# A change to a kernel

A Trainium2 kernel in raw Bass. Each change is traced through the code before it is run; then its result is given, and at the end why.

## The inputs

From the reference program:

~~~python
kernel_name = 'mk_seq_postln_d2_jaxref_r8_ea76f7'
~~~

The reference program's inputs, by name, type and shape:

~~~text
L0_attn_inputs: float32 [4, 512, 128]
L0_attn_ln_gamma: float32 [128]
L0_attn_ln_beta: float32 [128]
L0_attn_Wq: float32 [16, 16]
L0_attn_bq: float32 [16]
L0_attn_Wk: float32 [16, 16]
L0_attn_bk: float32 [16]
L0_attn_Wv: float32 [16, 16]
L0_attn_bv: float32 [16]
L0_attn_Wp: float32 [16, 16]
L0_attn_u_bias: float32 [8, 16]
L0_attn_v_bias: float32 [8, 16]
L0_attn_Wo: float32 [128, 128]
L0_attn_bo: float32 [128]
L0_ffn_rms_w: float32 [128]
L0_ffn_gate_w: float32 [8, 128]
L0_ffn_W1: float32 [8, 128, 512]
L0_ffn_b1: float32 [8, 512]
L0_ffn_W2: float32 [8, 512, 128]
L0_ffn_b2: float32 [8, 128]
L1_attn_W_in: float32 [128, 512]
L1_attn_b_in: float32 [512]
L1_attn_conv_w: float32 [256, 1, 3]
L1_attn_conv_b: float32 [256]
L1_attn_Wa: float32 [256, 256]
L1_attn_ba: float32 [256]
L1_attn_Wb: float32 [256, 256]
L1_attn_bb: float32 [256]
L1_attn_Wc: float32 [256, 256]
L1_attn_bc: float32 [256]
L1_attn_Wo: float32 [256, 128]
L1_attn_bo: float32 [128]
L1_attn_gamma: float32 [128]
L1_attn_beta: float32 [128]
L1_ffn_router_w: float32 [128, 14]
L1_ffn_w1: float32 [14, 128, 256]
L1_ffn_b1: float32 [14, 256]
L1_ffn_w2: float32 [14, 256, 128]
L1_ffn_b2: float32 [14, 128]
~~~

## The kernel

This version passes the check below. Parts that the changes do not touch are left out, as marked.

~~~python
from contextlib import ExitStack
import numpy as np
import concourse.bass as bass
from concourse import mybir
from concourse.alu_op_type import AluOpType as ALU
F32 = mybir.dt.float32
I32 = mybir.dt.int32
U32 = mybir.dt.uint32
ACT = mybir.ActivationFunctionType
AX = mybir.AxisListType
P = 128
B, S, D = 4, 512, 128
TB = S // P
NTOK = B * TB
H, DH = 8, 16
HG = 4
# ... lines 17 to 20 left out
INNER = 256
NC = INNER // P
RING = 3
HP = 32
# ... lines 25 to 53 left out
COL_B, WIDE_B = columns(FIELDS_E)
COL_R, WIDE_R = columns(FIELDS_R)
def plan_attention():
    jobs, plan = [], []
# ... lines 58 to 95 left out
    for b in range(B):
# ... lines 97 to 105 left out
        at(base + 31, ("job", "logits", b))
        at(base + 32, ("job", "rank", b))
        at(base + 33, ("scatter", b))
    plan += [("score", 0), ("exp", 0, 0), ("exp", 0, 1), ("score", 1)]
    for s in range(STEPS + 2 * per + 2):
        if s < STEPS:
            plan.append(("turn", s, 0))
        if TB <= s < STEPS + TB:
            plan.append(("values", s // TB - 1, s % TB))
            if (s // TB - 1) % 2 == 1 and s % TB == TB - 1:
                plan.append(("ctx", (s // TB - 1) // 2))
        if s < STEPS:
            plan.append(("turn", s, 1))
        if s + 1 < STEPS:
            plan += [("exp", s + 1, 0), ("exp", s + 1, 1)]
        for e in later.pop(s, []):
            put(e)
        if s + 2 < STEPS:
            plan.append(("score", s + 2))
    assert not later, later
    return jobs, plan
def plan_after_experts(l, steps_of=lambda b: [("normed", b)]):
    plan = [("sum", 0)]
    for b in range(1, B + 1):
        if b < B:
            plan.append(("sum", b))
# ... lines 132 to 158 stand in the diff
    power = {e: k + 1 for k, e in enumerate(e for e in plan if e[0] in ("stats", "post", "rms"))}
    variance = {e: k + 1 for k, e in enumerate(e for e in plan if e[0] in ("stats", "post"))}
    middle = plan_recurrence()
    final = plan_after_experts(1)
# ... lines 163 to 169 stand in the diff
    out_view = out.rearrange("b (t p) d -> p (b t) d", p=P)
    with ExitStack() as ctx:
        def sb(name, shape, dt=F32):
            return ctx.enter_context(nc.sbuf_tensor(name, shape, dt))
        def sem(name):
            return ctx.enter_context(nc.semaphore(name))
        banks = ctx.enter_context(nc.psum_tensor("banks", [P, 8, 512], F32))
        bank = [banks[:, i, :] for i in range(8)]
        ca = sb("ca", [P, WIDE_A])
        cb = sb("cb", [P, WIDE_B])
        def A(name, rows=slice(None)):
            at, w = COL_A[name]
            return ca[rows, at:at + w]
        def C(name, a=0, n=None, rows=slice(None)):
            at, w = COL_B[name]
            return cb[rows, at + a:at + a + (w - a if n is None else n)]
        QW = S + 1
# ... lines 187 to 195 left out
            return v
        ka, kb, qb, qa = by_batch(S), by_batch(S), by_batch(S), by_batch(QW)
        wp1 = arena1[:, 0:E1 * WW1]
        wbuf = arena1[:, E1 * WW1:E1 * WW1 + RING * WW].rearrange("p (r w) -> p r w", r=RING)
# ... lines 200 to 207 stand in the diff
        att = arena2[:, E0 * WW0:E0 * WW0 + ATT2]
        arena3 = sb("arena3", [P, 2 * 2 * TB * S])
        probT = arena3[:, :].rearrange("p (r j t q) -> p r j t q", r=2, j=HG, t=TB)
        cr2 = arena3[:, 0:WIDE_R]
        def R(name, a=0, n=None, rows=slice(None)):
            at, w = COL_R[name]
            return cr2[rows, at + a:at + a + (w - a if n is None else n)]
        xa = sb("xa", [P, NTOK, D])
        xbw = sb("xb", [P, NTOK, DW])
        xcw = sb("xc", [P, NTOK, DW])
        xb, xc = xbw[:, :, 0:D], xcw[:, :, 0:D]
        z = sb("z", [P, TB, D])
        xnT = sb("xnT", [P, QW])
# ... lines 221 to 229 left out
        t2 = sb("t2", [P, S])
        t3 = sb("t3", [P, S])
        work = sb("work", [P, 4 * S])
        prob = work[:, :].rearrange("p (r k) -> p r k", r=4)
        hT = work[:, 0:RING * F0].rearrange("p (r f) -> p r f", r=RING)
# ... lines 235 to 240 stand in the diff
        wqT = t3[:, 0:P]
        sel = t2[:, 0:HG * DH]
        wo = sb("wo", [P, D])
# ... lines 244 to 253 left out
        xnT2 = sb("xnT2", [P, S])
        zeros = sb("zeros", [P, DW])
        lg = sb("lg", [P, NTOK * E1])
# ... lines 257 to 259 left out
        own_flat, upto_flat, run = (sb(n, [P, E1 * each]) for n in ("own", "upto_tile", "run"))
# ... lines 261 to 269 left out
        xTs = t2[:, 0:RING * P].rearrange("p (r q) -> p r q", r=RING)
        rec_at = [0]
        def rec(*dims):
            n = int(np.prod(dims))
            v = arena2[:, rec_at[0]:rec_at[0] + n]
# ... lines 275 to 288 stand in the diff
        s_ct = sem("s_ct")
        s_cb = sem("s_cb")
        s_w0 = sem("s_w0")
# ... lines 292 to 305 left out
        s_v = sem("s_v")
# ... lines 307 to 325 left out
        s_cr = sem("s_cr")
# ... lines 327 to 330 left out
        s_gath = [[sem(f"s_gath{l}_{b}") for b in range(B)] for l in range(2)]
        s_xload = [[sem(f"s_xload{l}_{r}") for r in range(RING)] for l in range(2)]
        s_ystore = [[sem(f"s_ystore{l}_{r}") for r in range(RING)] for l in range(2)]
        s_xT = [sem(f"s_xT{l}") for l in range(2)]
        s_xTs = [sem(f"s_xTs{l}") for l in range(2)]
        s_wb = [sem(f"s_wb{l}") for l in range(2)]
        s_h = [sem(f"s_h{l}") for l in range(2)]
        s_act = [sem(f"s_act{l}") for l in range(2)]
# ... lines 339 to 344 stand in the diff
        s_rpe = sem("s_rpe")
        s_rsg = sem("s_rsg")
        s_conv = sem("s_conv")
        s_rs = sem("s_rs")
        s_uf = sem("s_uf")
        s_u = sem("s_u")
        s_rg = sem("s_rg")
        s_ract = sem("s_ract")
        s_bu = sem("s_bu")
        s_scan = sem("s_scan")
        s_cy = sem("s_cy")
        s_ro = sem("s_ro")
# ... lines 357 to 360 left out
        DA, PT, CTX, JOB = bank[4], bank[5], bank[6], bank[7]
# ... lines 362 to 365 left out
        early = {"pem": PT, "wqT": bank[4], "fold": CTX, "bias": PT, "zT": JOB, "k": bank[2], "t1": bank[3], "t2": bank[0], "corr": bank[1]}
        n_early = 9
        job_bank = [early[j[0]] if k < n_early else JOB for k, j in enumerate(jobs)]
# ... lines 369 to 378 left out
        def _(eng):
# ... lines 380 to 383 left out
            eng.dma_start(cb[:, :], cb_in[:, 0:WIDE_B]).then_inc(s_cb, 16)
# ... lines 385 to 423 left out
        def _(eng):
# ... lines 425 to 441 left out
            def scatter(l, b, rows_from):
# ... lines 443 to 447 left out
            for e in plan:
# ... lines 449 to 491 left out
                elif kind == "delta":
# ... lines 493 to 497 left out
                    eng.tensor_tensor(delta[:, i, :, :], A("ident").unsqueeze(1).broadcast_to([P, HG, P]),
                                      corr[:, b % 2, i, g * HG:(g + 1) * HG].unsqueeze(2).broadcast_to([P, HG, P]),
                                      ALU.mult).then_inc(s_delta, 1)
                elif kind == "post":
# ... lines 502 to 504 left out
                    eng.tensor_scalar(dev[:, 0, :], mv[:, 1, :, 1], 1.0, 1e-5, ALU.mult, ALU.add).then_inc(s_gstep, 1)
# ... lines 506 to 511 left out
                elif kind == "rms":
                    eng.wait_ge(s_pow, power[("post", b)])
                    eng.tensor_tensor(rstd[:, 3, :], dev[:, 0, :], rstd[:, 1, :], ALU.mult).then_inc(s_gstep, 1)
                    steps[0] += 1
                    eng.wait_ge(s_gstep, steps[0])
                    eng.tensor_tensor(rstd[:, 3, :], rstd[:, 3, :], rstd[:, 2, :], ALU.mult).then_inc(s_pow, 1)
                elif kind == "post2" and b < B - 1:
                    eng.wait_ge(s_pow, power[("post", b)])
                    for t in range(TB):
                        eng.tensor_scalar(xb[:, b * TB + t, :], xb[:, b * TB + t, :], mv[:, 1, t, 0:1],
                                          rstd[:, 1, t:t + 1], ALU.subtract, ALU.mult).then_inc(s_x1, 1)
            nvar = len(variance)
            def results(l, nt):
                def tokens(m, r, turn):
                    eng.wait_ge(s_xload[l][r], 16 * (turn + 1))
                    eng.tensor_copy(back[:, m:m + 1], xt[:, r, D:DW].bitcast(I32)).then_inc(s_back[l], 1)
                def store(m, r):
                    eng.wait_ge(s_yb[l], m + 1)
                    eng.wait_ge(s_back[l], m + 1)
                    eng.indirect_dma_start(ys[l][:, :], bass.IndirectOffsetOnAxis(ap=back[:, m:m + 1], axis=0),
                                           yb[:, r, :], None, bounds_check=B * S - 1, oob_is_err=False)\
# ... lines 533 to 542 left out
            def both_deviations(b):
                tiles = slice(b * TB, (b + 1) * TB)
                eng.wait_ge(s_var, nvar + place_of[(0, "sum", b)])
                eng.wait_ge(s_gstep, steps[0])
                eng.tensor_scalar(rstda[:, 0, tiles], mva[:, 0, tiles, 1], 1.0, 1e-5, ALU.mult, ALU.add).then_inc(s_gstep, 1)
                eng.tensor_scalar(rstda[:, 1, tiles], mva[:, 0, tiles, 1], 1.0 + 1e-5, 1e-10, ALU.mult, ALU.add)\
                   .then_inc(s_gstep, 1)
                steps[0] += 2
                eng.wait_ge(s_gstep, steps[0])
# ... lines 552 to 558 stand in the diff
                elif kind == "sum":
                    both_deviations(b)
                elif kind == "out":
                    deviations(0, kind, b, 0)
                elif kind == "u":
                    for c in range(NC):
# ... lines 565 to 581 stand in the diff
                    deviations(1, kind, b, 0)
        @block.scalar
        def _(eng):
            for kind, *w in plan:
                if kind == "exp":
# ... lines 587 to 591 left out
                    eng.activation(prob[:, r, :], bank[r], ACT.Exp, bias=nmax[:, s % 2, jj:jj + 1]).then_inc(s_exp, 1)
                elif kind == "turn":
                    s, jj = w
                    _, _, v, i, j0 = place_of_step(s)
# ... lines 596 to 598 left out
                    eng.activation(probT[:, v % 2, j0 + jj, :, i % 2 * P:(i % 2 + 1) * P], PT.rearrange("p (t q) -> p t q", t=TB),
                                   ACT.Copy).then_inc(s_pTs, 1)
                elif kind == "ctx":
# ... lines 602 to 605 left out
                    eng.activation(cxr, CTX, ACT.Copy).then_inc(s_cx, 1)
                elif kind == "job" and jobs[w[0]][0] in by_act:
# ... lines 608 to 610 left out
                    if name == "wqT":
                        eng.activation(wqT, job_bank[k][:, 0:P], ACT.Copy).then_inc(s_outa, 1)
                    elif name == "fold":
                        eng.activation(wo[:, :], bank[4][:, P:2 * P], ACT.Copy).then_inc(s_wo, 1)
                        eng.activation(wt[:, :], job_bank[k], ACT.Copy).then_inc(s_outa, 1)
                    elif name == "zT":
                        if b:
                            eng.wait_ge(s_job, number[("t2", b - 1, NG - 1)] + 1)
                        eng.activation(xnT[:, 0:S], job_bank[k], ACT.Identity, bias=A("beta"), scale=A("gamma"))\
                           .then_inc(s_outa, 1)
                    else:
                        if b:
                            eng.wait_ge(s_job, number[("out", b - 1)] + 1)
                        eng.activation(cxT, job_bank[k], ACT.Copy).then_inc(s_outa, 1)
            def router_exp(l, E):
                eng.wait_ge(s_pick[l], B)
                eng.activation(lg[:, 0:NTOK * E], lg[:, 0:NTOK * E], ACT.Exp).then_inc(s_rte, 1)
            def experts(l, nt, F, func):
                CH = F // P
                def tile(m, r, first):
# ... lines 631 to 633 left out
                    for c in range(CH):
                        eng.activation(hT[:, r, c * P:(c + 1) * P], bank[r][:, c * P:(c + 1) * P], func,
                                       bias=wbuf[:, r, 2 * F + c:2 * F + c + 1]).then_inc(s_act[l], 1)
                for m in range(2 * RING):
                    tile(m, m % RING, m < RING)
                with eng.Fori(2, nt // RING) as it:
                    for r in range(RING):
# ... lines 641 to 682 stand in the diff
        def _(eng):
            ident = A("ident")
            eng.wait_ge(s_ca, 16)
            def warm(n, into):
                for _ in range(n):
                    eng.matmul(into, ident, ca[:, 0:512], start=True, stop=True)
            def ranks(l, b, into):
                E = (E0, E1)[l]
# ... lines 691 to 693 left out
                mm = eng.matmul(into_te, C("ones"), upto_tile[:, 0:E, 0:TB].rearrange("p e t -> p t e"),
                                start=False, stop=True)
                if b == B - 1:
                    mm = eng.matmul(into[:, TB * E:(TB + 1) * E], C("ones"), upto_tile[:, 0:E, TB], start=True, stop=True)
                return mm
            used = {}
            for kind, *w in plan:
                if kind == "score":
                    s = w[0]
                    b, g, _, i, j0 = place_of_step(s)
# ... lines 704 to 717 left out
                    def diagonal(jj):
                        rows = slice(HP * (j0 + jj), HP * (j0 + jj + 1))
                        return eng.matmul(DA[:, jj * P:(jj + 1) * P], qa[rows, r, g, mine], ka[rows, r, g, mine],
                                          start=True, stop=True)
                    def before(jj):
                        rows = slice(HP * (j0 + jj), HP * (j0 + jj + 1))
# ... lines 724 to 726 left out
                    def behind(jj):
                        rows = slice(HP * (j0 + jj), HP * (j0 + jj + 1))
# ... lines 729 to 737 left out
                elif kind == "turn":
# ... lines 739 to 742 left out
                    for t in range(TB):
                        mm = eng.transpose(PT[:, t * P:(t + 1) * P], prob[:, 2 * (s % 2) + jj, t * P:(t + 1) * P], ident)
                    mm.then_inc(s_pT, 1)
                elif kind == "values":
# ... lines 747 to 754 left out
                    for j in range(HG):
                        h = g * HG + j
                        mm = eng.matmul(CTX[HP * j:HP * (j + 1), 2 * P * hh:2 * P * (hh + 1)],
# ... lines 758 to 760 left out
                elif kind == "job":
# ... lines 762 to 769 left out
                    if name == "pem":
                        mm = eng.matmul(bk[:, 0:H], A("wp"), A("pem"), start=True, stop=True)
                    elif name == "wqT":
# ... lines 773 to 776 left out
                        mm = eng.transpose(bk[:, 0:P], A("wq"), ident)
                    elif name == "fold":
                        eng.wait_ge(*after("wqT", 0))
                        for n, m in enumerate(("m1_0", "m2_0", "m1_1", "m2_1")):
                            mm = eng.matmul(bk[:, n * P:(n + 1) * P], wqT, A(m), start=True, stop=True)
                    elif name == "bias":
# ... lines 783 to 787 left out
                        mm = eng.matmul(bk[:, 4 + H:4 + 2 * H], colB, pm1[:, :], start=True, stop=True)
                    elif name == "zT":
                        eng.wait_ge(s_z, TB * (a[0] + 1))
                        for t in range(TB):
                            mm = eng.transpose(bk[:, t * P:(t + 1) * P], z[:, t, :], ident)
                    elif name == "k":
                        eng.wait_ge(*after("zT", a[0]))
                        mm = eng.matmul(bk, A(f"wk{a[1]}"), xnT[:, 0:S], start=True, stop=True)
                    elif name == "v":
                        eng.wait_ge(*after("zT", a[0]))
                        for t in range(TB):
                            mm = eng.matmul(bk[:, t * D:(t + 1) * D], xnT[:, t * P:(t + 1) * P],
                                            A("wv").rearrange("p (h d) -> p h d", h=H)[:, :, 0:DH],
                                            start=True, stop=True)
                    elif name in ("t1", "t2"):
# ... lines 803 to 806 left out
                        mm = eng.matmul(bk, wt[:, n * P:(n + 1) * P], xnT[:, 0:S], start=True, stop=True)
                    elif name == "corr":
# ... lines 809 to 811 left out
                        for t in range(TB):
                            mm = eng.matmul(bk[:, t * H:(t + 1) * H], xnT[:, t * P + 1:(t + 1) * P + 1],
                                            few[:, 4:4 + H], start=True, stop=True)
                    elif name == "ctxT":
                        eng.wait_ge(s_cx, a[0] + 1)
                        for t in range(TB):
                            mm = eng.transpose(bk[:, t * P:(t + 1) * P], cxr[:, t * P:(t + 1) * P], ident)
                    elif name == "cxT":
                        eng.wait_ge(*after("ctxT", NG * a[0] + NG - 1))
                        for t in range(TB):
                            mm = eng.transpose(bk[:, t * P:(t + 1) * P], cxq[:, t, :], ident)
                    elif name == "out":
                        eng.wait_ge(*after("cxT", a[0]))
                        eng.wait_ge(s_wo, 1)
                        for t in range(TB):
                            mm = eng.matmul(bk[:, t * D:(t + 1) * D], cxT[:, t * P:(t + 1) * P], wo[:, :],
                                            start=True, stop=True)
                    elif name == "xT":
                        eng.wait_ge(s_xn2, TB * (a[0] + 1))
                        for t in range(TB):
                            mm = eng.transpose(bk[:, t * P:(t + 1) * P], xc[:, a[0] * TB + t, :], ident)
                    elif name == "logits":
                        eng.wait_ge(*after("xT", a[0]))
                        eng.wait_ge(s_cb, 16)
                        for t in range(TB):
                            mm = eng.matmul(bk[:, t * E0:(t + 1) * E0], xnT2[:, t * P:(t + 1) * P], C("gate"),
                                            start=True, stop=True)
                    elif name == "rank":
                        mm = ranks(0, a[0], bk)
                    mm.then_inc(s_job, 1)
# ... lines 842 to 844 left out
            def experts(l, nt, F):
                CH = F // P
                def transpose(m, r, it):
# ... lines 848 to 850 left out
                    eng.transpose(bank[6][:, 0:P], xt[:, r, 0:D], ident).then_inc(s_xT[l], 1)
                def hidden(m, r, first):
# ... lines 853 to 856 left out
                    for c in range(CH):
                        mm = eng.matmul(bank[r][:, c * P:(c + 1) * P], wbuf[:, r, c * P:(c + 1) * P], xTs[:, r, :],
                                        start=True, stop=True)
                    mm.then_inc(s_h[l], 1)
                def result(m, r, first):
# ... lines 862 to 864 left out
                    for c in range(CH):
                        mm = eng.matmul(bank[3 + r][:, 0:D], hT[:, r, c * P:(c + 1) * P],
                                        wbuf[:, r, F + c * D:F + (c + 1) * D], start=(c == 0), stop=(c == CH - 1))
                    mm.then_inc(s_y[l], 1)
# ... lines 869 to 877 left out
                        hidden(it * RING + (r - 1), (r - 1) % RING, False)
                        result(it * RING + (r - 2), (r - 2) % RING, False)
                hidden(nt - 1, RING - 1, False)
# ... lines 881 to 924 stand in the diff
                    for t in range(TB):
                        mm = eng.transpose(bank[6][:, t * P:(t + 1) * P], xb[:, b * TB + t, :], ident)
                    mm.then_inc(s_turn, 1)
                elif kind == "logits":
                    eng.wait_ge(s_took, turn[("router", b)])
                    for t in range(TB):
                        mm = eng.matmul(bank[6][:, t * E1:(t + 1) * E1], xnT2[:, t * P:(t + 1) * P], R("router"),
                                        start=True, stop=True)
                    mm.then_inc(s_turn, 1)
                elif kind == "rank":
                    eng.wait_ge(s_took, turn[("logits", b)])
                    ranks(1, b, bank[6]).then_inc(s_turn, 1)
            experts(1, NT1, F1)
        @block.vector
        def _(eng):
            last = [None]
            tally = {}
            def count(s):
                tally[s.name] = tally.get(s.name, 0) + 1
                last[0] = (s, tally[s.name])
                return s
            def own():
                eng.wait_ge(*last[0])
# ... lines 948 to 957 left out
            def stats(rows, half_, sem_out):
                own()
                for t in range(TB):
                    eng.bn_stats(st[:, t, :], rows(t)).then_inc(count(s_v), 1)
# ... lines 962 to 969 left out
            def choose(l, b, logits, freed):
                E = (E0, E1)[l]
                N = TB * E
                K = (C, R)[l]
# ... lines 974 to 978 left out
                eng.tensor_reduce(top, by_tile(logits, E), AX.X, ALU.max).then_inc(count(s_v), 1)
# ... lines 980 to 983 left out
                eng.scalar_tensor_tensor(out=pick[:, 0:N], in0=part, scalar=0.0, in1=K(f"rev{l}", 0, N),
                                         op0=ALU.is_ge, op1=ALU.mult).then_inc(count(s_v), 1)
# ... lines 986 to 991 left out
                eng.tensor_tensor_scan(upto_flat[:, 0:E * each], run[:, 0:E * each], own_flat[:, 0:E * each], 0.0,
                                       ALU.mult, ALU.add).then_inc(count(s_pick[l]), 1)
            def put_in_place(l, b, found, freed):
                E = (E0, E1)[l]
# ... lines 996 to 1006 left out
            def tabulate(l, totals, nt, width):
                E = (E0, E1)[l]
# ... lines 1009 to 1014 left out
                held = t3[0:1, 0:nt * E].rearrange("p (m e) -> p m e", e=E)
# ... lines 1016 to 1050 left out
            for kind, *w in plan:
# ... lines 1052 to 1123 left out
                elif kind == "job" and jobs[w[0]][0] not in by_act:
# ... lines 1125 to 1173 left out
                    elif name == "ctxT":
                        b, g = divmod(a[0], NG)
                        rows = bk.rearrange("p (t j d) -> p t j d", t=TB, j=HG)
# ... lines 1177 to 1198 left out
            def experts(l, nt, F, width, wp):
# ... lines 1200 to 1205 left out
                def turned(m, r, first):
# ... lines 1207 to 1209 left out
                    eng.tensor_copy(xTs[:, r, :], bank[6][:, 0:P]).then_inc(s_xTs[l], 1)
                def result(m, r, turn, first):
                    eng.wait_ge(s_y[l], m + 1)
                    if not first:
                        eng.wait_ge(s_ystore[l][r], turn * 16)
                    eng.wait_ge(s_wb[l], m + 1)
                    eng.tensor_tensor(yb[:, r, :], bank[3 + r][:, 0:D], wbuf[:, r, 2 * F + F // P:width], ALU.add)\
# ... lines 1217 to 1231 left out
            def stats_of(rows, k, tiles):
                own()
                for t in tiles:
                    eng.bn_stats(sta[:, t, :], rows[:, t, :]).then_inc(count(s_v), 1)
# ... lines 1236 to 1238 left out
            def normed_of(dst, rows, k, tiles, sem_each, stat=0):
                own()
                for t in tiles:
                    eng.tensor_scalar(dst(t), rows[:, t, :], mva[:, stat, t, 0:1], rstda[:, k, t:t + 1],
                                      ALU.subtract, ALU.mult).then_inc(count(sem_each), 1)
            def returned(l, b, tiles):
                eng.wait_ge(s_gath[l][b], 16)
                own()
                for t in tiles:
                    eng.scalar_tensor_tensor(out=xc[:, t, :], in0=xa[:, t, :], scalar=sm[:, 4, t:t + 1],
                                             in1=xb[:, t, :], op0=ALU.mult, op1=ALU.add).then_inc(count(s_v), 1)
                stats_of(xc, 0, tiles)
            npow = len(power)
# ... lines 1252 to 1262 stand in the diff
                    returned(0, b, tiles)
                elif kind == "normed":
                    eng.wait_ge(s_pow, npow + place_of[(0, "sum", b)])
                    normed_of(lambda t: xb[:, t, :], xc, 0, tiles, s_v)
# ... lines 1267 to 1310 stand in the diff
                    eng.scalar_tensor_tensor(out=xb[:, b * TB:(b + 1) * TB, :], in0=xb[:, b * TB:(b + 1) * TB, :],
                                             scalar=2.0, in1=bank[7][:, :].rearrange("p (t d) -> p t d", t=TB),
                                             op0=ALU.mult, op1=ALU.add).then_inc(count(s_res), 1)
                    stats_of(xb, 0, tiles)
# ... lines 1315 to 1326 stand in the diff
                elif kind == "rank":
                    eng.wait_ge(s_turn, turn[(kind, b)])
                    put_in_place(1, b, bank[6], s_took)
            tabulate(1, bank[6][0:1, TB * E1:(TB + 1) * E1], NT1, WW1)
            gates(1, E1)
            experts(1, NT1, F1, WW1, wp1)
            for kind, b in final:
                tiles = range(b * TB, (b + 1) * TB)
                if kind == "sum":
                    returned(1, b, tiles)
                elif kind == "normed":
                    eng.wait_ge(s_pow, npow + place_of[(1, "sum", b)])
                    normed_of(lambda t: xc[:, t, :], xc, 0, tiles, s_fin)
def kernel(**inputs):
# ... lines 1341 to 1345 left out
    div = np.exp(np.arange(0, D, 2, dtype=f32) * f32(-np.log(10000.0) / D)).astype(np.float64)
# ... lines 1347 to 1419 left out
    def experts(w1, b1, w2, b2):
        E, _, F = w1.shape
# ... lines 1422 to 1434 left out
~~~

## The check

Each version is built for the chip and then run in the instruction-level simulator with its race detector on. The run must end, and the outputs must be finite and agree with the reference within bounds. A version can fail by a data race, a semaphore race, a deadlock, NaN or inf, wrong values, a read of memory that it has not written, or a refusal by the build. The simulator fills memory that was never written with NaN and refuses most reads of bytes that still belong to an earlier tile. The race detector takes semaphore waits and drains, with what follows from them, as order. Queue order serves between TensorE's matmuls and transposes, except in the row-tile case below; on another engine it does not order a compute instruction's write after an earlier compute instruction's read, whatever the distance. It also counts as data races, when nothing orders them, two engines on one PSUM bank and 32-partition quadrant, reads included; two matmuls from different row tiles of one tiling mode into one bank and quadrant; and two Pool instructions in which different Q7 cores both read or both write the same 16 partitions, the cores being counted from each operand's start partition. A wait on an engine's compute instruction covers its earlier compute instructions. Most reads of SBUF or PSUM bytes last written under another tensor's name are refused, padding included.

## Change 1, to the kernel above

~~~diff
--- before.py
+++ after.py
@@ -132,27 +132,17 @@
         plan += steps_of(b - 1)
     return plan
 def plan_recurrence():
-    head = {0: [("z", 0), ("in", 0), ("normed", 0)], 1: [("conv", 0), ("normed", 1)], 2: [("normed", 2)],
-            3: [("normed", 3)]}
-    plan = plan_after_experts(0, lambda b: head[b])
-    for b in range(B + 1):
-        if b + 1 < B:
-            plan += [("z", b + 1), ("in", b + 1)]
-        if b < B:
-            plan += [("u", b)]
-        if b >= 1:
-            plan += [("out", b - 1)]
-        if b < B:
-            plan += [("gate", b)]
-        if b + 1 < B:
-            plan += [("conv", b + 1)]
-        if b >= 1:
-            plan += [("x3", b - 1), ("router", b - 1)]
-        if b < B:
-            plan += [("scan", b)]
-        if b >= 1:
-            plan += [("logits", b - 1), ("rank", b - 1), ("scatter", b - 1)]
-    return plan
+    return [
+        ("sum", 0), ("sum", 1), ("z", 0), ("turn", 0), ("in", 0), ("normed", 0), ("z", 1), ("turn", 1), ("sum", 2),
+        ("conv", 0), ("sc", 0), ("sg", 0), ("in", 1), ("u", 0), ("z", 2), ("turn", 2), ("conv", 1), ("sc", 1), ("sg", 1),
+        ("gate", 0, 0), ("normed", 1), ("u", 1), ("sum", 3), ("gate", 0, 1), ("scan", 0, 0), ("normed", 2), ("z", 3),
+        ("in", 2), ("sg", 2), ("scan", 0, 1), ("turn", 3), ("conv", 2), ("gate", 1, 0), ("sc", 2), ("u", 2), ("out", 0),
+        ("gate", 1, 1), ("scan", 1, 0), ("x3", 0), ("router", 0), ("normed", 3), ("in", 3), ("sg", 3), ("conv", 3),
+        ("scan", 1, 1), ("logits", 0), ("gate", 2, 0), ("sc", 3), ("u", 3), ("rank", 0), ("scatter", 0), ("out", 1),
+        ("gate", 2, 1), ("scan", 2, 0), ("x3", 1), ("router", 1), ("scan", 2, 1), ("logits", 1), ("gate", 3, 0),
+        ("rank", 1), ("scatter", 1), ("out", 2), ("gate", 3, 1), ("scan", 3, 0), ("x3", 2), ("router", 2),
+        ("scan", 3, 1), ("logits", 2), ("rank", 2), ("out", 3), ("scatter", 2), ("x3", 3), ("router", 3), ("logits", 3),
+        ("rank", 3), ("scatter", 3)]
 def build(nc, x_in, ca_in, ct_in, cb_in, wp0_in, wp1_in, out):
     jobs, plan = plan_attention()
     number = {j: k for k, j in enumerate(jobs)}
@@ -163,7 +153,7 @@
     order = [(0, *e) for e in middle if e[0] in ("sum", "out")]
     order += [(1, *e) for e in final if e[0] == "sum"]
     place_of = {e: k + 1 for k, e in enumerate(order)}
-    turn = {e: k + 1 for k, e in enumerate(e for e in middle if e[0] in ("in", "router", "logits", "rank"))}
+    turn = {e: k + 1 for k, e in enumerate(e for e in middle if e[0] in ("turn", "router", "logits", "rank"))}
     xs = [nc.dram_tensor(f"regions_{l}", ((E + 1) * REGION, DW), F32, kind="Internal").ap() for l, E in ((0, E0), (1, E1))]
     ys = [nc.dram_tensor(f"returned_{l}", (B * S, D), F32, kind="Internal").ap() for l in range(2)]
     x_view = x_in.rearrange("b (t p) d -> p (b t) d", p=P)
@@ -200,8 +190,7 @@
         def T(name):
             at, w = COL_T[name]
             return ct[:, at:at + w]
-        PJ = S + 2
-        REC = NC * (2 * PJ + 5 * S * 2 + 2 * S)
+        REC = NC * 2 * 7 * S
         ATT2 = 2 * TB * H * HP + TB * HG * P + 3 * S
         arena2 = sb("arena2", [P, max(E0 * WW0 + ATT2, REC)])
         wp0 = arena2[:, 0:E0 * WW0]
@@ -235,6 +224,7 @@
         yb = work[:, RING * F0:RING * (F0 + D)].rearrange("p (r d) -> p r d", r=RING)
         rinv = sb("rinv", [P, TB, HG])
         col = sb("col", [P, 8])
+        cwb = sb("cwb", [P, NC])
         colB = t1[:, 0:P]
         pm1 = sb("pm1", [P, H])
         wt = sb("wt", [P, 4 * P])
@@ -275,14 +265,8 @@
             rec_at[0] += n
             names = "abc"[:len(dims)]
             return v.rearrange(f"p ({' '.join(names)}) -> p {' '.join(names)}", **{k: d for k, d in zip(names, dims)})
-        pj = rec(2, NC, PJ)
-        sg = rec(2, NC, S)
-        uu = rec(2, NC, S)
-        ga = rec(2, NC, S)
-        gb = rec(2, NC, S)
-        gc = rec(2, NC, S)
-        cv = rec(NC, S)
-        sc = rec(NC, S)
+        pj, cv, sg, uu, ga, gb, gc = (rec(2, NC, S) for _ in range(7))
+        xns = (xnT[:, 0:S], t2[:, :])
         assert rec_at[0] <= REC
         s_x = [sem(f"s_xin{k}") for k in range(2)]
         s_ca = sem("s_ca")
@@ -339,6 +323,7 @@
         s_y = [sem(f"s_y{l}") for l in range(2)]
         s_yb = [sem(f"s_yb{l}") for l in range(2)]
         s_z1 = sem("s_z1")
+        s_cwb = sem("s_cwb")
         s_turn = sem("s_turn")
         s_took = sem("s_took")
         s_rp = sem("s_rp")
@@ -552,7 +537,7 @@
                 eng.tensor_tensor(rstda[:, :, tiles], rstda[:, :, tiles],
                                   half[:, 0:2 * TB].rearrange("p (k t) -> p k t", k=2), ALU.pow).then_inc(s_pow, 1)
             results(0, NT0)
-            for kind, b in middle:
+            for kind, b, *half_of in middle:
                 r = b % 2
                 if kind == "scatter":
                     scatter(1, b, xbw)
@@ -565,17 +550,14 @@
                         eng.wait_ge(s_uf, NC * b + c + 1)
                         eng.wait_ge(s_rsg, NC * b + c + 1)
                         eng.tensor_tensor(uu[:, r, c, :], uu[:, r, c, :], sg[:, r, c, :], ALU.mult).then_inc(s_u, 1)
-                elif kind == "gate":
-                    for c in range(NC):
-                        eng.wait_ge(s_ract, 3 * (NC * b + c) + 2)
-                        eng.tensor_tensor(gb[:, r, c, :], gb[:, r, c, :], uu[:, r, c, :], ALU.mult).then_inc(s_bu, 1)
                 elif kind == "scan":
-                    for c in range(NC):
-                        eng.wait_ge(s_scan, NC * b + c + 1)
-                        eng.wait_ge(s_ract, 3 * (NC * b + c) + 3)
-                        eng.tensor_tensor(ga[:, r, c, :], ga[:, r, c, :], gc[:, r, c, :], ALU.mult).then_inc(s_cy, 1)
-                        eng.wait_ge(s_cy, 2 * (NC * b + c) + 1)
-                        eng.tensor_tensor(ga[:, r, c, :], ga[:, r, c, :], uu[:, r, c, :], ALU.add).then_inc(s_cy, 1)
+                    c = half_of[0]
+                    n = NC * b + c
+                    eng.wait_ge(s_ract, 3 * n + 1)
+                    eng.tensor_tensor(gb[:, r, c, :], gb[:, r, c, :], uu[:, r, c, :], ALU.mult).then_inc(s_bu, 1)
+                    eng.wait_ge(s_scan, n + 1)
+                    eng.wait_ge(s_ract, 3 * n + 3)
+                    eng.tensor_tensor(ga[:, r, c, :], ga[:, r, c, :], gc[:, r, c, :], ALU.mult).then_inc(s_cy, 1)
             results(1, NT1)
             for kind, b in final:
                 if kind == "sum":
@@ -641,42 +623,48 @@
                         tile(it * RING + r, r, False)
             router_exp(0, E0)
             experts(0, NT0, F0, ACT.Silu)
-            for kind, b in middle:
+            for kind, b, *half_of in middle:
                 r = b % 2
-                if kind == "in":
+                if kind == "turn":
                     eng.wait_ge(s_cr, 16)
+                    eng.wait_ge(s_turn, turn[("turn", b)])
+                    if b >= 2:
+                        eng.wait_ge(s_rp, 2 * NC * (b - 1))
+                    eng.activation(xns[r], bank[6], ACT.Identity, bias=R("beta1"), scale=R("gamma1")).then_inc(s_took, 1)
+                elif kind == "in":
+                    eng.wait_ge(s_cwb, NC)
                     for c in range(NC):
                         eng.wait_ge(s_rp, 2 * NC * b + c + 1)
                         if b >= 2:
-                            eng.wait_ge(s_conv, NC * (b - 2) + c + 1)
-                        eng.activation(pj[:, r, c, 2:2 + S], bank[c][:, :], ACT.Identity, bias=R("bin", c, 1))\
-                           .then_inc(s_rpe, 1)
+                            eng.wait_ge(s_uf, NC * (b - 2) + c + 1)
+                        eng.activation(pj[:, r, c, :], bank[c], ACT.Identity, bias=R("bin", c, 1)).then_inc(s_rpe, 1)
+                        eng.activation(cv[:, r, c, :], bank[c], ACT.Identity, bias=cwb[:, c:c + 1],
+                                       scale=R("cw", 3 * c + 2, 1)).then_inc(s_rpe, 1)
+                elif kind == "sg":
                     for c in range(NC):
                         eng.wait_ge(s_rp, 2 * NC * b + NC + c + 1)
                         if b >= 2:
                             eng.wait_ge(s_u, NC * (b - 2) + c + 1)
-                        eng.activation(sg[:, r, c, :], bank[NC + c][:, :], ACT.Sigmoid, bias=R("bin", NC + c, 1))\
+                        eng.activation(sg[:, r, c, :], bank[NC + c], ACT.Sigmoid, bias=R("bin", NC + c, 1))\
                            .then_inc(s_rsg, 1)
-                elif kind == "conv":
+                elif kind == "sc":
                     for c in range(NC):
                         eng.wait_ge(s_conv, NC * b + c + 1)
-                        if b >= 1:
-                            eng.wait_ge(s_uf, NC * (b - 1) + c + 1)
-                        eng.activation(sc[:, c, :], cv[:, c, :], ACT.Sigmoid, bias=R("cb", c, 1)).then_inc(s_rs, 1)
+                        eng.activation(pj[:, r, c, :], cv[:, r, c, :], ACT.Sigmoid, bias=R("cb", c, 1)).then_inc(s_rs, 1)
                 elif kind == "gate":
-                    for c in range(NC):
-                        for q, (dst, f, bias) in enumerate(((ga, ACT.Sigmoid, "ba"), (gb, ACT.Sigmoid, "bb"),
-                                                            (gc, ACT.Tanh, "bc"))):
-                            eng.wait_ge(s_rg, 3 * (NC * b + c) + q + 1)
-                            if b >= 2:
-                                if q == 0:
-                                    eng.wait_ge(s_ro, b - 1)
-                                if q == 1:
-                                    eng.wait_ge(s_scan, NC * (b - 2) + c + 1)
-                                if q == 2:
-                                    eng.wait_ge(s_cy, 2 * (NC * (b - 2) + c) + 1)
-                            eng.activation(dst[:, r, c, :], bank[4 + (3 * (NC * b + c) + q) % 2][:, :], f,
-                                           bias=R(bias, c, 1)).then_inc(s_ract, 1)
+                    c = half_of[0]
+                    for q, (dst, f, bias) in enumerate(((gb, ACT.Sigmoid, "bb"), (ga, ACT.Sigmoid, "ba"),
+                                                        (gc, ACT.Tanh, "bc"))):
+                        v = 3 * (NC * b + c) + q
+                        eng.wait_ge(s_rg, v + 1)
+                        if b >= 2:
+                            eng.wait_ge(*((s_scan, NC * (b - 2) + c + 1), (s_ro, b - 1), (s_cy, NC * (b - 2) + c + 1))[q])
+                        eng.activation(dst[:, r, c, :], bank[4 + v % 2], f, bias=R(bias, c, 1)).then_inc(s_ract, 1)
+                elif kind == "router":
+                    eng.wait_ge(s_turn, turn[(kind, b)])
+                    if b:
+                        eng.wait_ge(s_turn, turn[("logits", b - 1)])
+                    eng.activation(xnT2[:, :], bank[6], ACT.Copy).then_inc(s_took, 1)
             router_exp(1, E1)
             experts(1, NT1, F1, ACT.Gelu)
         @block.tensor
@@ -881,44 +869,45 @@
                 result(nt - 2, RING - 2, False)
                 result(nt - 1, RING - 1, False)
             experts(0, NT0, F0)
-            for kind, b in middle:
+            for kind, b, *half_of in middle:
                 r = b % 2
                 if (kind, b) in turn and turn[(kind, b)] > 1:
                     eng.wait_ge(s_took, turn[(kind, b)] - 1)
-                if kind == "in":
+                if kind == "turn":
                     eng.wait_ge(s_z1, TB * (b + 1))
                     for t in range(TB):
                         mm = eng.transpose(bank[6][:, t * P:(t + 1) * P], z[:, t, :], ident)
                     mm.then_inc(s_turn, 1)
-                    eng.wait_ge(s_took, turn[("in", b)])
+                elif kind == "in":
+                    eng.wait_ge(s_took, turn[("turn", b)])
                     eng.wait_ge(s_cr, 16)
                     for c in range(2 * NC):
                         if b and c < NC:
-                            eng.wait_ge(s_rpe, NC * (b - 1) + c + 1)
+                            eng.wait_ge(s_rpe, 2 * (NC * (b - 1) + c) + 2)
                         if b and c >= NC:
                             eng.wait_ge(s_rsg, NC * (b - 1) + c - NC + 1)
-                        eng.matmul(bank[c][:, :], R("win", c * P, P), xnT[:, 0:S], start=True, stop=True)\
-                           .then_inc(s_rp, 1)
+                        eng.matmul(bank[c], R("win", c * P, P), xns[r], start=True, stop=True).then_inc(s_rp, 1)
                 elif kind == "gate":
+                    c = half_of[0]
                     eng.wait_ge(s_u, NC * (b + 1))
-                    for c in range(NC):
-                        for q, name in enumerate(("wa", "wb", "wc")):
-                            v = 3 * (NC * b + c) + q
-                            if v >= 2:
-                                eng.wait_ge(s_ract, v - 1)
-                            for k in range(NC):
-                                mm = eng.matmul(bank[4 + v % 2][:, :], R(name, k * INNER + c * P, P), uu[:, r, k, :],
-                                                start=(k == 0), stop=(k == NC - 1))
-                            mm.then_inc(s_rg, 1)
+                    for q, name in enumerate(("wb", "wa", "wc")):
+                        v = 3 * (NC * b + c) + q
+                        if v >= 2:
+                            eng.wait_ge(s_ract, v - 1)
+                        for k in range(NC):
+                            mm = eng.matmul(bank[4 + v % 2], R(name, k * INNER + c * P, P), uu[:, r, k, :],
+                                            start=(k == 0), stop=(k == NC - 1))
+                        mm.then_inc(s_rg, 1)
                 elif kind == "out":
-                    eng.wait_ge(s_cy, 2 * NC * (b + 1))
+                    eng.wait_ge(s_cy, NC * (b + 1))
                     if b:
                         eng.wait_ge(s_res, b)
                     for t in range(TB):
                         eng.matmul(bank[7][:, t * P:(t + 1) * P], ident, R("bo1"), start=True, stop=False)
                         for k in range(NC):
-                            mm = eng.matmul(bank[7][:, t * P:(t + 1) * P], ga[:, r, k, t * P:(t + 1) * P],
-                                            R("wo1", k * D, D), start=False, stop=(k == NC - 1))
+                            for rows in (uu, ga):
+                                mm = eng.matmul(bank[7][:, t * P:(t + 1) * P], rows[:, r, k, t * P:(t + 1) * P],
+                                                R("wo1", k * D, D), start=False, stop=(k == NC - 1 and rows is ga))
                     mm.then_inc(s_ro, 1)
                 elif kind == "router":
                     eng.wait_ge(s_x3, TB * (b + 1))
@@ -1252,11 +1241,10 @@
             tabulate(0, JOB[0:1, TB * E0:(TB + 1) * E0], NT0, WW0)
             gates(0, E0)
             experts(0, NT0, F0, WW0, wp0)
-            for r in range(2):
-                for c in range(NC):
-                    own()
-                    eng.memset(pj[:, r, c, 0:2], 0.0).then_inc(count(s_v), 1)
-            for kind, b in middle:
+            eng.wait_ge(s_cr, 16)
+            for c in range(NC):
+                eng.tensor_tensor(cwb[:, c:c + 1], R("cw", 3 * c + 2, 1), R("bin", c, 1), ALU.mult).then_inc(count(s_cwb), 1)
+            for kind, b, *half_of in middle:
                 r = b % 2
                 tiles = range(b * TB, (b + 1) * TB)
                 if kind == "sum":
@@ -1267,44 +1255,35 @@
                 elif kind == "z":
                     eng.wait_ge(s_pow, npow + place_of[(0, "sum", b)])
                     if b:
-                        eng.wait_ge(s_turn, turn[("in", b - 1)])
+                        eng.wait_ge(s_turn, turn[("turn", b - 1)])
                     normed_of(lambda t: z[:, t - b * TB, :], xc, 1, tiles, s_z1)
-                elif kind == "in":
-                    eng.wait_ge(s_cr, 16)
-                    eng.wait_ge(s_turn, turn[("in", b)])
-                    if b:
-                        eng.wait_ge(s_rp, 2 * NC * b)
-                    eng.tensor_scalar(xnT[:, 0:S], bank[6][:, :], R("gamma1"), R("beta1"), ALU.mult, ALU.add)\
-                       .then_inc(count(s_took), 1)
                 elif kind == "conv":
                     for c in range(NC):
-                        eng.wait_ge(s_rpe, NC * b + c + 1)
-                        if b:
-                            eng.wait_ge(s_rs, NC * (b - 1) + c + 1)
+                        eng.wait_ge(s_rpe, 2 * (NC * b + c) + 2)
                         own()
-                        eng.tensor_scalar(cv[:, c, :], pj[:, r, c, 0:S], R("cw", 3 * c, 1), None, ALU.mult)\
-                           .then_inc(count(s_v), 1)
-                        for k in (1, 2):
+                        for k in (1, 0):
+                            late = 2 - k
+                            eng.scalar_tensor_tensor(out=cv[:, r, c, late:S], in0=pj[:, r, c, 0:S - late],
+                                                     scalar=R("cw", 3 * c + k, 1), in1=cv[:, r, c, late:S],
+                                                     op0=ALU.mult, op1=ALU.add)\
+                               .then_inc(count(s_v if k else s_conv), 1)
                             own()
-                            eng.scalar_tensor_tensor(out=cv[:, c, :], in0=pj[:, r, c, k:k + S],
-                                                     scalar=R("cw", 3 * c + k, 1), in1=cv[:, c, :],
-                                                     op0=ALU.mult, op1=ALU.add)\
-                               .then_inc(count(s_conv if k == 2 else s_v), 1)
                 elif kind == "u":
                     for c in range(NC):
                         eng.wait_ge(s_rs, NC * b + c + 1)
                         if b >= 2:
-                            eng.wait_ge(s_cy, 2 * NC * (b - 1))
+                            eng.wait_ge(s_bu, NC * (b - 1))
                             eng.wait_ge(s_rg, 3 * NC * (b - 1))
-                        own()
-                        eng.scalar_tensor_tensor(out=uu[:, r, c, :], in0=cv[:, c, :], scalar=R("cb", c, 1),
-                                                 in1=sc[:, c, :], op0=ALU.add, op1=ALU.mult).then_inc(count(s_uf), 1)
+                            eng.wait_ge(s_ro, b - 1)
+                        eng.scalar_tensor_tensor(out=uu[:, r, c, :], in0=cv[:, r, c, :], scalar=R("cb", c, 1),
+                                                 in1=pj[:, r, c, :], op0=ALU.add, op1=ALU.mult).then_inc(count(s_uf), 1)
                 elif kind == "scan":
-                    for c in range(NC):
-                        eng.wait_ge(s_bu, NC * b + c + 1)
-                        own()
-                        eng.tensor_tensor_scan(ga[:, r, c, :], ga[:, r, c, :], gb[:, r, c, :], 0.0, ALU.mult, ALU.add)\
-                           .then_inc(count(s_scan), 1)
+                    c = half_of[0]
+                    n = NC * b + c
+                    eng.wait_ge(s_bu, n + 1)
+                    eng.wait_ge(s_ract, 3 * n + 2)
+                    eng.tensor_tensor_scan(ga[:, r, c, :], ga[:, r, c, :], gb[:, r, c, :], 0.0, ALU.mult, ALU.add)\
+                       .then_inc(count(s_scan), 1)
                 elif kind == "out":
                     eng.wait_ge(s_ro, b + 1)
                     own()
@@ -1315,12 +1294,6 @@
                 elif kind == "x3":
                     eng.wait_ge(s_pow, npow + place_of[(0, "out", b)])
                     normed_of(lambda t: xb[:, t, :], xb, 0, tiles, s_x3)
-                elif kind == "router":
-                    eng.wait_ge(s_turn, turn[(kind, b)])
-                    if b:
-                        eng.wait_ge(s_turn, turn[("logits", b - 1)])
-                    own()
-                    eng.tensor_copy(xnT2[:, :], bank[6][:, :]).then_inc(count(s_took), 1)
                 elif kind == "logits":
                     eng.wait_ge(s_turn, turn[(kind, b)])
                     choose(1, b, bank[6][:, 0:TB * E1], s_took)
~~~

### Trace

1. Hunks in order.
- `plan_recurrence` becomes a literal list. It adds `turn`, `sc` and `sg`, and splits `gate` and `scan` by half `c`.
- `turn` is keyed on `turn`, `router`, `logits`, `rank`.
- `REC` is resized, and `cwb` and `s_cwb` are new. `pj`, `cv`, `sg`, `uu`, `ga`, `gb`, `gc` are all (2, NC, S). `xns` is `xnT` and `t2`.
- Pool `scan` now does gb*uu, then ga*gc. The `+uu` moves to the PE.
- ScalarE takes `turn` and `router` (bank 6 reads, `s_took` increments), writes `pj` and `cv` in `in`, and writes the sigmoid over `pj`.
- PE: `turn` is split from `in`, gate order is wb, wa, wc, and `out` multiplies both `uu` and `ga`.
- VectorE: the `pj` memset, `in` and `router` go; `cwb`, a two-step conv, and new waits in `u` and `scan` come.

2. Space and first writes. REC was 2*(1028+5120+1024)=14344 words and is now 2*2*7*512=14336, so the assertion holds. `cwb` is 8 bytes a partition. ScalarE reads it after `wait_ge(s_cwb, NC)`, and two vector instructions raise that to 2. `R("cw")` is covered on VectorE by `wait_ge(s_cr, 16)`.

3. Is the convolution still the same sum? `cv` starts as cw2*x + cw2*bin, as `cwb` supplies. Then k=1 adds cw1*pj[0:S-1] at columns 1 up, and k=0 adds cw0*pj[0:S-2] at columns 2 up. The skipped columns are what the zero padding gave. `own()` follows each step. `s_rpe` rises 2 per half, so `2*(NC*b+c)+2` is 2, 4, ..., 16. The values agree.

4. Reuse of `pj` and `cv`. ScalarE `in` 2 waits `s_uf >= c+1`, so the vector `u` 0 that reads both has finished. `sc` overwrites `pj` only after `s_conv`, whose increment follows both conv reads. These two buffers are ordered.

5. `uu`, for b=2: vector `u` waits `s_bu>=2`, `s_rg>=6`, `s_ro>=1`. These cover the Pool read, the gate matmuls and the out matmuls of batch 0. In the list `("u", 2)` stands before `("out", 0)`; can this lock? PE reaches `out` 0 after gate (1,0), which needs `s_u>=4`, from `u` 1, and ScalarE's drains. `out` 0 itself needs `s_cy>=2` from Pool scans 0, listed before `u` 2. None needs vector `u` 2. For b=3, `out` 1 needs `s_cy>=4`, `s_res>=1` and, ahead of it on PE, `rank` 0 after vector `logits` 0. Vector does all its shares before `u` 3. No cycle there.

6. Gates. For n=0: gb at `s_ract` 1, ga at 2, gc at 3. Pool waits `3n+1`, vector `3n+2`, Pool `3n+3`; at n=7 these are 22, 23, 24. Reuse waits for b=2, c=0 are `s_scan>=1`, `s_ro>=1`, `s_cy>=1`, matching the last readers. PE `out` adds uu@wo1 and ga@wo1, equal to (ga*gc+uu)@wo1, with `start=False` after the bias matmul and stop on the last.

7. `xns`. ScalarE `turn` 2 waits `s_rp>=4`, the matmuls of `in` 0; `turn` 3 waits 8. The first write of `t2` (turn 1) follows `s_turn`, which PE raises after its experts(0) reads of `xTs`. Users of `t2` among left-out lines cannot be judged.

8. Bank 6 and `s_took`. The order of `turn` is turn 0, 1, 2, 3, router 0, logits 0, router 1, ... with rank 0 next after logits 0. PE waits `s_took >= turn-1` before each, and each increment needs `s_turn` at its own number. Though two engines now increment `s_took`, the increments form a chain. PE's waits remain exact.

9. VectorE's private count of `s_took` is another matter. The helper is `tally[s.name] = tally.get(s.name, 0) + 1; last[0] = (s, tally[s.name])`, and `own()` is `eng.wait_ge(*last[0])`. The tally counts only vector increments. Before the change, `in`, `router`, `choose` and `put_in_place` were all on VectorE, so tally and semaphore value were equal. Now ScalarE adds 4+4 increments that the tally never sees, while `choose(1, b, bank[6], s_took)` and `put_in_place(1, b, bank[6], s_took)` are unchanged.

10. By number at `logits` 0: `s_took` is already 5 (four turns and router 0), and the vector increment makes it 6. Its tally is 1. An `own()` directly after it waits `s_took >= 1`, met since turn 0. Formerly it waited for the just-issued instruction's value. At `rank` 0 the tally is 2 against 7, and the shortfall grows to 8 by the end.

11. Does an `own()` depend on it? In `choose`, `tensor_reduce(top, ...)` counts `s_v`; four lines are left out; then `scalar_tensor_tensor(out=pick..., in0=part, ...)` reads `part`. The line that writes `part` and increments `freed` is left out. What is printed fits: `freed` is passed for the last reader of the logits, and every increment printed in `choose` goes through `count`. If `part` is written with `count(freed)`, the read of `part` follows with an empty wait.

12. What does that cost? The Trainium skill's VectorE page says the DRAIN between vector operations does not make a same-engine read-after-write safe and that a semaphore is needed. The wait of step 10 does not name the producer, so the write of `part` and its read would be unordered. The same applies in `put_in_place` if an `own()` follows its `s_took` increment; those lines are left out too.

13. Could this be a semaphore race instead? The increments are serialized by step 8, so a threshold of 1 is met by one increment, ScalarE's turn 0. It is the wrong increment, yet unambiguous. The consequence is unordered accesses to SBUF.

14. `xnT2` on ScalarE: `router` b waits `s_turn >= turn[("logits", b-1)]`, so the last readers are done, and PE `logits` waits `s_took` of router. This move is ordered.

15. Weighing: plan order, counts, values and space hold. The one fault is the vector tally for a semaphore now shared with ScalarE, first met at `logits` 0. It rests on `choose` counting `freed`, which the old all-vector tally strongly suggests. The forecast is a data race on VectorE's own scratch in `choose`. The remaining doubt is the left-out lines.

Verdict before the run: it fails with a data race (chance of passing: 24 in 100).

### Result

The version failed with a data race.

~~~text
RaceCondition: Single-core race (core 0)
READ(lg) without proper synchronization with prior op WRITE(lg) which is DVE instruction #618, but this READ is only synchronized with DVE instructions through #617.
Prior Instruction I-6470 : DVE TensorTensor wait:S[s_v]>=268 out=[dt.float32@lg_set:[[224, 128], [1, 56]]] in=[dt.float32@banks_set+3072:[[4096, 128], [1, 56]], dt.float32@sm_set:[[96, 128], [1, 4], [0, 14]]] op=AluOpType.subtract  update:S[s_took]++1
Current Instruction I-6472 : DVE TensorScalarPtr wait:S[s_took]>=1 out=[dt.float32@pick_set:[[56, 128], [1, 56]]] in=[dt.float32@lg_set:[[224, 128], [1, 56]], 0, dt.float32@arena3_set+2466:[[8192, 128], [1, 56]]] op0=AluOpType.is_ge reverse0=False op1=AluOpType.mult reverse1=False apply_transpose=False is_tensor_scalar_addr=False is_scalar_tensor_tensor=True is_tensor_tensor_scan=False negate_second_output=False  update:S[s_v]++1
~~~

## Trying a fix

Steps 9 to 11 found this: I-6470 writes `lg` and raises `s_took`. I-6472 reads `lg` but waits only `s_took>=1`, met since turn 0. Setting the tally to `turn[(kind, b)] - 1` before `choose` and `put_in_place` makes `own()` name the vector increment; both calls share the slip.

~~~diff
--- before.py
+++ after.py
@@ -1297,7 +1297,9 @@
                 elif kind == "logits":
                     eng.wait_ge(s_turn, turn[(kind, b)])
+                    tally[s_took.name] = turn[(kind, b)] - 1
                     choose(1, b, bank[6][:, 0:TB * E1], s_took)
                 elif kind == "rank":
                     eng.wait_ge(s_turn, turn[(kind, b)])
+                    tally[s_took.name] = turn[(kind, b)] - 1
                     put_in_place(1, b, bank[6], s_took)
             tabulate(1, bank[6][0:1, TB * E1:(TB + 1) * E1], NT1, WW1)
~~~

At `logits` 0 the wait becomes `s_took>=6`, at `rank` 0 it becomes 7, each reached only by the vector instruction. Later ScalarE increments follow through `s_turn`, so the waits stay exact, and no buffer grows. The count assumes one `freed` increment per call, as PE's own waits do. The change also removed VectorE's `own()` calls in `in`, `router`, `u` and `scan`; a left-out line that leaned on one could still race. Chance of passing: 77 in 100.

The patched version passed the check.

The pass bears out the waits of 6 and the PE's counts. The patch cures the fault: `own()` now names VectorE's own increment. ScalarE keeps its moved work, and nothing is given up. The forecast's list of removed `own()` calls is wrong on one place: the old VectorE `in` branch had none. That `put_in_place` shared the slip rests on left-out lines. Its line changes nothing once the first stands: in `turn` each `rank` comes next after its `logits`, so with one counted `freed` increment per call the tally already holds `turn[(kind, b)] - 1` there. The patched version was not run on a chip.

## Why change 1 failed

The deciding rule comes from the code (tally against semaphore value) and from the Trainium skill's VectorE page, which says the DRAIN does not make a same-engine read after write safe and that such reads were measured stale. A chip is therefore exposed as well; this kernel was not run on one. The same `own()` and `choose` lines stand in the first passing kernel, where every `s_took` increment was VectorE's.

The trace in hindsight. Steps 9 and 10 decided it: the private tally, and the numbers at `logits` 0; recounted, both hold, as do 2 against 7 at `rank` 0 and the final shortfall of 8.

Step 8's run "router 0, logits 0, router 1" is out of order as written, though the same sentence then puts `rank` 0 rightly next after `logits` 0: the list gives `router` 0, `logits` 0, `rank` 0, then `router` 1, so `rank` 0 is seventh and `router` 1 eighth.

Step 11 inferred from left-out lines that the write of `part` counts `freed`. The message settles it. Step 12's similar suspicion about `put_in_place` is not settled. Step 7 left other users of `t2` open; the pass of the patched version, which keeps `xns`, raised no objection.

To carry over. When work that raises a semaphore moves to another engine, check every helper that derives a wait value from a per-engine count of that semaphore: an extra incrementer makes its waits pass early.
